# A change to a kernel

A Trainium2 kernel in raw Bass. Each change is traced through the code before it is run; then its result is given, and at the end why.

## The inputs

The reference program's inputs, by name, type and shape:

~~~text
L0_attn_x: float32 [8, 512, 128]
L0_attn_w_qkv: float32 [128, 384]
L0_attn_w_out: float32 [128, 128]
L0_attn_b_out: float32 [128]
L0_ffn_w_gate: float32 [352, 128]
L0_ffn_w_up: float32 [352, 128]
L0_ffn_w_down: float32 [128, 352]
L1_attn_Wq: float32 [128, 128]
L1_attn_bq: float32 [128]
L1_attn_Wk: float32 [128, 128]
L1_attn_bk: float32 [128]
L1_attn_Wv: float32 [128, 128]
L1_attn_bv: float32 [128]
L1_attn_Wo: float32 [128, 128]
L1_attn_bo: float32 [128]
L1_ffn_Wr1: float32 [128, 32]
L1_ffn_br1: float32 [32]
L1_ffn_Wr2: float32 [32, 8]
L1_ffn_br2: float32 [8]
L1_ffn_Ws1: float32 [128, 512]
L1_ffn_bs1: float32 [512]
L1_ffn_Ws2: float32 [512, 128]
L1_ffn_bs2: float32 [128]
L1_ffn_We1: float32 [8, 128, 512]
L1_ffn_be1: float32 [8, 512]
L1_ffn_We2: float32 [8, 512, 128]
L1_ffn_be2: float32 [8, 128]
~~~

## The kernel

This version passes the check below. Parts that the changes do not touch are left out, as marked.

~~~python
import concourse.bass as bass
from concourse import mybir
from concourse.alu_op_type import AluOpType as ALU
from contextlib import ExitStack
FP32 = mybir.dt.float32
BF16 = mybir.dt.bfloat16
I32 = mybir.dt.int32
U32 = mybir.dt.uint32
ACT = mybir.ActivationFunctionType
AX = mybir.AxisListType
P = 128
B, T = 8, 512
NT = T // P
NH, HD = 16, 8
NP = 3
HALF = 64
EARLY = 4
VW = HD + 1
HG = 4
F0 = 352
FC = [(0, 128), (128, 128), (256, 96)]
QB = 16
E, FE = 8, 512
EC = FE // P
EPS = 1e-5
SCALE = 1.0 / float(HD) ** 0.5
SLOTS = 16
NEX = 2
NMX = 3
TWO_ONES = 1.0 + 127 * 2.0 ** -16
TS = 256
CAP = B * T + TS
ROWS = E * CAP
XW = P + 2
PLANE = B * T + 1
TILE_SLOTS = (9, 11, 13, 15)
AHEAD = len(TILE_SLOTS)
FIRST_UNITS, FIRST_NEXT = 12, 6
FIRST_SHIFT = 3
NTILE = 2 * B * T // TS + E - 1
NFULL = -(-(2 * (B - 1) * T - E * (TS - 1)) // TS)
WROW = FE + EC * P + EC + P
NW, NX, NRES = 4, 4, 4
LAST = B - 1
def head(g, j):
    return (g // 2 * HG + j) * 2 + g % 2
def main_rows(u):
    return slice(u * HALF, u * HALF + HALF)
def rest_rows(u):
    return slice(HALF - HD, HALF) if u else slice(HALF, HALF + HD)
def max_row(u, a):
    return HALF - HD - 2 + a if u else HALF + HD + a
def score_rows(u):
    return slice(0, P) if u else slice(0, HALF + HD + 2)
def phase(l, b):
    if l == 0:
        return max(0, 2 * b - 1)
    return 2 * b + 2 if b < LAST else 2 * B - 1
class Banks:
    def __init__(self, n):
        self.n = n
        self.place = {}
    def take(self, name):
        self.place[name] = len(self.place)
        return self.at(name)
    def at(self, name):
        i = self.place[name]
        return i % self.n, i // self.n
def two_layers(nc, x, w_qkv, w_out0, b_out0, w_gate, w_up, w_down, wqT, wkT, wvT, woT, bq, bk, bv, bo,
               wr1, br1, wr2, br2, w1s, b1s, w2s, b2s, wmoe, scratch, rest, xsort, y2, base, out):
    ctx = ExitStack()
    with ctx:
        def sb(name, shape, dt=FP32):
            return ctx.enter_context(nc.sbuf_tensor(name, shape, dt))
        def sem(name):
            return ctx.enter_context(nc.semaphore(name))
# ... lines 77 to 91 left out
        iota8, ebase = sb("iota8", [P, E]), sb("ebase", [P, E])
        iota_t, token = sb("iota_t", [P, NTILE]), sb("token", [P, NT])
        minus_half, table_out = sb("minus_half", [P, NT]), sb("table_out", [P, 8 * B + 2 * AHEAD])
        upper_f = sb("upper_f", [P, P])
        upper, ones = sb("upper", [P, P], BF16), sb("ones", [P, P], BF16)
# ... lines 97 to 142 left out
        one8 = sb("one8", [P, E])
        t_exp, t_row = sb("t_exp", [P, NTILE]), sb("t_row", [P, NTILE])
        w_row, x_row = sb("w_row", [P, NTILE], I32), sb("x_row", [P, NTILE], I32)
        end_row = sb("end_row", [P, E], I32)
        plane = [sb("plane0", [P, 2]), sb("plane1", [P, 2])]
        no_token = [sb("no_token0", [P, 2]), sb("no_token1", [P, 2])]
        aside = sb("aside", [P, NTILE, 2])
        y_row = sb("y_row", [P, NTILE, 2], I32)
        spare = [qs[0][:, :, :].rearrange("p h t -> p (h t)").bitcast(FP32), ks[0][:, :, :].rearrange("p h t -> p (h t)").bitcast(FP32)]
        wbuf = [spare[i // 2][:, i % 2 * WROW:(i % 2 + 1) * WROW] for i in range(NW)]
        xg = [spare[i // 2][:, 2 * WROW + i % 2 * 2 * XW:2 * WROW + (i % 2 + 1) * 2 * XW].rearrange("p (h c) -> p h c", c=XW) for i in range(NX)]
        behind_x = 2 * WROW + 4 * XW
        xgT = [spare[i][:, behind_x:behind_x + 2 * P] for i in range(2)]
        yo = [spare[i][:, behind_x + 2 * P:behind_x + 4 * P] for i in range(2)]
        hm = [work[:, 0:EC * TS].rearrange("p (c t) -> p c t", c=EC),
              h_sb[:, :, :].rearrange("p t f -> p (t f)")[:, 0:EC * TS].rearrange("p (c t) -> p c t", c=EC)]
        over_tiles = [spare[i][:, behind_x + 4 * P:behind_x + 4 * P + NTILE * E].rearrange("p (i e) -> p i e", e=E)
                      for i in range(2)]
        after, used = over_tiles
# ... lines 162 to 165 left out
        ring_bank = ctx.enter_context(nc.psum_tensor("ring", [P, 512], FP32))
        acc = ctx.enter_context(nc.psum_tensor("sums", [P, 512], FP32))
        mx = [ctx.enter_context(nc.psum_tensor(f"mx{i}", [P, 2, 512], FP32)) for i in range(NMX)]
# ... lines 169 to 195 left out
        tiles_ready, y_row_ready, ends_ready = sem("tiles_ready"), sem("y_row_ready"), sem("ends_ready")
        w_in = [sem(f"w_in{i}") for i in range(NW)]
        xg_in = [sem(f"xg_in{i}") for i in range(NX)]
        y_out = [sem("y_out0"), sem("y_out1")]
        yb_in, fb_in = [sem(f"yb_in{i}") for i in range(NRES)], [sem(f"fb_in{i}") for i in range(NRES)]
# ... lines 201 to 203 left out
        N_EARLY, N_LATE = 16 * 4, 16 * 6
        N_MAX, N_STACK, N_ROWS = 16 * 2, 16 * 8, 16 * 4
        def wait(eng, s, value):
            if value > 0:
                eng.wait_ge(s, value)
        def ring_read(eng, name):
            eng.wait_ge(ring_free, ring.at(name)[1] + 1)
        def pair_read(eng, name):
            p, before = pairs.at(name)
            eng.wait_ge(mx_free[p], before + 1)
        def slot_of(l, b, k):
            return phase(l, b) * SLOTS + k
        def fp4_piece(n):
            start = n * 3 * P
            return work[:, start:min(start + 3 * P, 6 * P + F0)]
        def fp4_binade(n):
            return ex[:, 0, n, 0:fp4_piece(n).shape[1]]
# ... lines 221 to 231 left out
        def units_b(b, k):
            if b == 0:
                return [(0, 1, SLOTS - FIRST_NEXT + k)] if k < FIRST_NEXT else []
            return [(0, b + 1, k)] if b < LAST else []
        def rows_before(l, b):
            if l == 0:
                return (1, b - 1) if b >= 2 else (0, b)
            return (0, b + 2) if b < LAST else (1, LAST)
        block = ctx.enter_context(nc.Block())
        @block.tensor
        def _(pe):
            def to_ring(name):
                _, before = ring.take(name)
                wait(pe, ring_free, before)
                return ring_bank
            def transpose_tiles(name, src, cols=P):
                bank = to_ring(name)
                for t in range(NT):
                    done = pe.transpose(bank[0:cols, t * P:(t + 1) * P], src(t), ident[:, :])
                done.then_inc(ring_full, 1)
            def product(name, lhsT, rhs, rows=P, width=T):
                bank = to_ring(name)
                pe.matmul(bank[0:rows, 0:width], lhsT, rhs, start=True, stop=True).then_inc(ring_full, 1)
            def token_product(name, src, w, width=P):
                bank = to_ring(name)
                for t in range(NT):
                    done = pe.matmul(bank[:, t * width:(t + 1) * width], src[:, t * P:(t + 1) * P], w, start=True, stop=True)
                done.then_inc(ring_full, 1)
            def to_pair(name):
                p, before = pairs.take(name)
                wait(pe, mx_free[p], before)
                return mx[p], mx_full[p]
            def norm0(b):
                pe.wait_ge(xn_ready[0], b + 1)
                transpose_tiles(("xT0", b), lambda t: xn[0][:, t, :])
            def q0(b):
                ring_read(pe, ("xT0", b))
                product(("q0", b), wqkv_sb[:, 0:P], xnT[0][:, :])
            def k0(b):
                product(("k0", b), wqkv_sb[:, P:2 * P], xnT[0][:, :])
            def v0(b):
                token_product(("v0", b), xnT[0], wqkv_sb[:, 2 * P:3 * P])
            def quantized_x(b):
                pe.wait_ge(xq_ready, b + 1)
                transpose_tiles(("xqT", b), lambda t: xq[:, t, :])
# ... lines 277 to 337 left out
                    pe.wait_ge(rows_in[l][k // 8], (b + 1) * N_ROWS)
                bank, full = to_pair(("E", l, b, k, i))
                for j in range(2):
                    h, t = head(k // NT, 2 * i + j), k % NT
                    r = score_rows(h % 2)
                    done = pe.matmul(bank[:, j, :], ks[l][r, h, t * P:(t + 1) * P], qs[l][r, h, :], start=True, stop=True)
                done.then_inc(full, 1)
            pending = []
            def flush_sums():
                while pending:
                    weighted_sums(*pending.pop())
            def sums_transposed(l, b, t):
                if t == 0:
                    pe.wait_ge(acc_free, 2 * phase(l, b) + 3)
                bank = to_ring(("oT", l, b, t))
                for i in range(4):
                    done = pe.transpose(bank[:, i * P:(i + 1) * P], pv_sb[:, i % 2, (t + i // 2) * P:(t + i // 2 + 1) * P], ident[:, :])
                done.then_inc(ring_full, 1)
            def attention_transposed(l, b):
                ring_read(pe, ("oT", l, b, 2))
                transpose_tiles(("aT", l, b), lambda t: att[:, t, :])
            def attention_out(l, b):
                ring_read(pe, ("aT", l, b))
                token_product(("out", l, b), attT, wo_sb[l][:, :])
            def norm1(b):
                pe.wait_ge(xn_ready[1], b + 1)
                transpose_tiles(("xT1", b), lambda t: xn[1][:, t, 0:P])
            def q1(b):
                ring_read(pe, ("xT1", b))
                product(("q1", b), wq1_sb[:, :], xnT[1][:, :])
            def k1(b):
                product(("k1", b), wk1_sb[:, :], xnT[1][:, :])
            def v1(b):
                token_product(("v1", b), xnT[1], wv1_sb[:, :])
            def router_hidden(b):
                product(("r1", b), wr1_sb[:, :], xnT[1][:, :], rows=32)
            def router_logits(b):
                ring_read(pe, ("r1", b))
                token_product(("lg", b), r1_sb, wr2_sb[:, :], width=E)
            def shared_hidden(b, i):
                bank, full = to_pair(("H", b, i))
                for j in range(2):
                    c = 2 * i + j
                    done = pe.matmul(bank[:, j, :], w1_sb[:, c * P:(c + 1) * P], xnT[1][:, :], start=True, stop=True)
                done.then_inc(full, 1)
            def ranks(b):
                pe.wait_ge(mask_ready, b + 1)
                bank = to_ring(("rank", b))
                flat = mask[:, :, :].rearrange("p t e -> p (t e)")
                n = (NT + 1) * E
                pe.matmul(bank[:, 0:n], upper[:, :], flat, start=True, stop=False)
                for d in range(1, NT + 1):
                    done = pe.matmul(bank[:, d * E:n], ones[:, :], flat[:, 0:n - d * E], start=False, stop=d == NT)
                done.then_inc(ring_full, 1)
            def shared_out(b):
                pair_read(pe, ("H", b, 1))
                bank = to_ring(("o", b))
                for t in range(NT):
                    for c in range(EC):
                        done = pe.matmul(bank[:, t * P:(t + 1) * P], hs[:, c, t * P:(t + 1) * P], w2_sb[:, c, :],
                                         start=c == 0, stop=c == EC - 1)
                done.then_inc(ring_full, 1)
            def tile_in(i):
                pe.wait_ge(xg_in[i % NX], (i // NX + 1) * 16)
                bank = to_ring(("T", i))
                for h in range(2):
                    done = pe.transpose(bank[:, h * P:(h + 1) * P], xg[i % NX][:, h, 0:P], ident[:, :])
                done.then_inc(ring_full, 1)
            def tile_hidden(i):
                pe.wait_ge(w_in[i % NW], (i // NW + 1) * 16)
                ring_read(pe, ("T", i))
                bank, full = to_pair(("TH", i))
                for c in range(EC):
                    done = pe.matmul(bank[:, c // 2, c % 2 * TS:(c % 2 + 1) * TS], wbuf[i % NW][:, c * P:(c + 1) * P], xgT[i % 2],
                                     start=True, stop=True)
                done.then_inc(full, 1)
            def tile_out(i):
                pair_read(pe, ("TH", i))
                bank, full = to_pair(("TO", i))
                for h in range(2):
                    for c in range(EC):
                        done = pe.matmul(bank[:, 0, h * P:(h + 1) * P], hm[i % 2][:, c, h * P:(h + 1) * P],
                                         wbuf[i % NW][:, FE + c * P:FE + (c + 1) * P], start=c == 0, stop=c == EC - 1)
                done.then_inc(full, 1)
            def work_a(b, k, place):
                at = (k, place)
                if b <= LAST:
                    if at == ((0, "d") if b else (SLOTS - FIRST_UNITS, "a")):
                        max_rows(0, b, 1)
                    if at == (11, "a"):
                        ffn_hidden(b, 0)
                    if at == (12, "a"):
                        ffn_hidden(b, 1)
                    if at == (13, "a"):
                        ffn_hidden(b, 2)
                    if at == (14, "a"):
                        ffn_down(b)
                if 1 <= b < LAST:
                    if at == (0, "b"):
                        norm0(b + 1)
                    if at == (2 if b > 1 else 5, "a"):
                        q0(b + 1)
                    if at == (3 if b > 1 else 6, "a"):
                        k0(b + 1)
                if b >= 2:
                    if at == (4, "a"):
                        sums_transposed(1, b - 2, 0)
                    if at == (5, "a"):
                        sums_transposed(1, b - 2, 2)
                    if at == (6, "a"):
                        attention_transposed(1, b - 2)
                    if at == (7, "a"):
                        attention_out(1, b - 2)
                if b >= 1:
                    if at == (8, "d"):
                        v1(b - 1)
                    if b - 1 < LAST:
                        if at == (1, "d"):
                            router_hidden(b - 1)
                        if at == (3, "d"):
                            router_logits(b - 1)
                        if at == (10, "a"):
                            ranks(b - 1)
                    if at == (7, "b"):
                        shared_hidden(b - 1, 0)
                    if at == (8, "b"):
                        shared_hidden(b - 1, 1)
                    if b < B and at == (11 if b == 1 else 9, "a"):
                        max_rows(1, b - 1, 0)
                    if at == (15, "a"):
                        shared_out(b - 1)
            def work_b(b, k, place):
                at = (k, place)
                if b >= 1 and at == (0, "d"):
                    max_rows(1, b - 1, 1)
                if at == (2, "a"):
                    sums_transposed(0, b, 0)
                if at == (3, "a"):
                    sums_transposed(0, b, 2)
                if at == (4, "a"):
                    attention_transposed(0, b)
                if at == (5, "a"):
                    attention_out(0, b)
                if at == (8, "a"):
                    norm1(b)
                if at == (10 if b < LAST else 9, "a"):
                    q1(b)
                if at == ((10, "d") if b < LAST else (10, "a")):
                    k1(b)
                if b + 1 <= LAST:
                    if at == (1, "d"):
                        quantized_x(b + 1)
                    if at == (3, "d"):
                        v0(b + 1)
                    if at == (6, "b"):
                        gate_pair(b + 1, 0)
                    if at == (7, "b"):
                        gate_pair(b + 1, 1)
                    if at == (8, "b"):
                        up_pair(b + 1, 0)
                    if at == (11, "b"):
                        up_pair(b + 1, 1)
                    if at == (9, "a"):
                        max_rows(0, b + 1, 0)
                else:
                    if at == (8, "b"):
                        router_hidden(b)
                    if at == (9, "b"):
                        router_logits(b)
                    if at == (11, "a"):
                        ranks(b)
            def turn_a(b):
                for k in range(SLOTS):
                    if b <= LAST:
                        score_pair(0, b, k, 0)
                    else:
                        flush_sums()
                    work_a(b, k, "a")
                    if b <= LAST:
                        score_pair(0, b, k, 1)
                    work_a(b, k, "b")
                    for unit in units_a(b, k):
                        for i in range(2):
                            maxima(*unit, i)
                    work_a(b, k, "d")
                    flush_sums()
                    if b <= LAST:
                        pending.append((slot_of(0, b, k), 0, b, k))
                    else:
                        tile_step(AHEAD + k)
            def turn_b(b):
                for k in range(SLOTS):
                    if b >= 1:
                        score_pair(1, b - 1, k, 0)
                    else:
                        flush_sums()
                    work_b(b, k, "a")
                    if b >= 1:
                        score_pair(1, b - 1, k, 1)
                    work_b(b, k, "b")
                    for unit in units_b(b, k):
                        for i in range(2):
                            maxima(*unit, i)
# ... lines 541 to 546 left out
            def tile_step(i):
                if i == 0:
                    tile_in(0)
                if i + 1 < NTILE:
                    tile_in(i + 1)
                if i < NTILE:
                    tile_hidden(i)
                if i >= 1:
                    tile_out(i - 1)
# ... lines 556 to 602 left out
            turn_a(B)
            for k in range(SLOTS, NTILE + 1 - AHEAD):
                if k == 20:
                    max_rows(1, LAST, 0)
                for unit in units_a(B, k):
                    for i in range(2):
                        maxima(*unit, i)
                tile_step(AHEAD + k)
            max_rows(1, LAST, 1)
            for k in range(SLOTS):
                score_pair(1, LAST, k, 0)
                score_pair(1, LAST, k, 1)
                flush_sums()
                pending.append((slot_of(1, LAST, k), 1, LAST, k))
            flush_sums()
            sums_transposed(1, LAST, 0)
            sums_transposed(1, LAST, 2)
            attention_transposed(1, LAST)
            attention_out(1, LAST)
        @block.scalar
        def _(act):
            def from_ring(name):
                act.wait_ge(ring_full, ring.at(name)[1] + 1)
                return ring_bank
            def from_pair(name):
                p, before = pairs.at(name)
                act.wait_ge(mx_full[p], before + 1)
                return mx[p], mx_free[p]
            def copy_out(name, dst, rows=P, width=T):
                bank = from_ring(name)
                act.copy(dst, bank[0:rows, 0:width]).then_inc(ring_free, 1)
            def values0(b):
                bank = from_ring(("v0", b))
                wait(act, pv_done, slot_of(0, b - 1, SLOTS) if b else 0)
                act.copy(vs[0][:, :, :, VW:VW + HD].rearrange("p t h d -> p (t h) d"),
                         bank[:, :].rearrange("p (n d) -> p n d", d=HD)).then_inc(ring_free, 1)
            def qk_out(l, b, m):
                s = phase(l, b)
                wait(act, p3_ready, s)
                wait(act, early_out, s * N_EARLY)
                wait(act, late_out, s * N_LATE)
                bank = from_ring((f"q{l}" if m == 0 else f"k{l}", b))
                if l == 0:
                    act.copy(parts[:, 0, m, :], bank[:, :]).then_inc(first_ready, 1)
                    act.copy(qk_f[:, m, :], bank[:, :]).then_inc(ring_free, 1)
                else:
                    act.activation(parts[:, 0, m, :], bank[:, :], ACT.Identity, bias=bqk_sb[:, m:m + 1]).then_inc(first_ready, 1)
                    act.activation(qk_f[:, m, :], bank[:, :], ACT.Identity, bias=bqk_sb[:, m:m + 1]).then_inc(ring_free, 1)
            def load_table(function, n):
                act.activation(table_out[:, n:n + 1], minus_half[:, 0:1], function)
            def gates(b, i):
                if b >= 1:
                    load_table(ACT.Silu, 8 * b + 2 * i)
                bank, free = from_pair(("gate", b, i))
                act.activation(h_sb[:, 2 * i:2 * i + 2, :], bank[:, :, 0:F0], ACT.Silu).then_inc(free, 1)
                if b >= 1:
                    load_table(ACT.Exp, 8 * b + 2 * i + 1)
            def shared_hidden(b, i):
                load_table(ACT.Silu, 8 * b + 4 + 2 * i)
                bank, free = from_pair(("H", b, i))
                c = 2 * i
                act.activation(hs[:, c, :], bank[:, 0, :], ACT.Silu, bias=b1_sb[:, c:c + 1])
                act.activation(hs[:, c + 1, :], bank[:, 1, :], ACT.Silu, bias=b1_sb[:, c + 1:c + 2]).then_inc(free, 1)
                if b < LAST:
                    load_table(ACT.Exp, 8 * b + 5 + 2 * i)
            def exponentials(l, b, k, i):
                s = slot_of(l, b, k)
                if i == 0:
                    wait(act, pv_done, s - NEX + 1)
                bank, free = from_pair(("E", l, b, k, i))
                act.activation(ex[:, s % NEX, 2 * i:2 * i + 2, :], bank[:, :, :], ACT.Exp, scale=SCALE).then_inc(free, 1)
            def sums_out(l, b, n):
                act.wait_ge(pv_done, slot_of(l, b, 8 * n + 8))
                act.copy(pv_sb[:, n, :], acc[:, :]).then_inc(acc_free, 1)
            def max_rows(l, b, half):
                layer, batches = rows_before(l, b)
                wait(act, rows_in[layer][half], batches * N_ROWS)
                bank = from_ring(("m", l, b, half))
                act.copy(nm_hl[:, half, 0, :], bank[0:NH // 2, :]).then_inc(high_ready, 1)
            def router_hidden(b):
                bank = from_ring(("r1", b))
                act.activation(r1_sb[:, :], bank[0:32, :], ACT.Relu, bias=br1_sb[:, 0:1]).then_inc(ring_free, 1)
            def router_exp(b):
                act.wait_ge(lgd_ready, b + 1)
                act.activation(le[:, :, :], le[:, :, :], ACT.Exp).then_inc(le_ready, 1)
            def router_tanh(b):
                act.wait_ge(gd_ready, b + 1)
                act.activation(e2[:, :], e2[:, :], ACT.Tanh, scale=0.25).then_inc(e2_ready, 1)
            def tile_hidden(i):
                bank, free = from_pair(("TH", i))
                for c in range(EC):
                    done = act.activation(hm[i % 2][:, c, :], bank[:, c // 2, c % 2 * TS:(c % 2 + 1) * TS], ACT.Silu,
                                          bias=wbuf[i % NW][:, FE + EC * P + c:FE + EC * P + c + 1])
                done.then_inc(free, 1)
            def work_a(b, k, place):
                at = (k, place)
                if b >= 2 and at == (1, "a"):
                    sums_out(1, b - 2, 1)
                if b <= LAST:
                    if at == (9, "a"):
                        sums_out(0, b, 0)
                    if at == ((0, "d") if b else (SLOTS - FIRST_UNITS, "a")):
                        max_rows(0, b, 1)
                    if at == (11, "a"):
                        copy_out(("hT", b, 0), hqT[:, 0, :])
                    if at == (12, "a"):
                        copy_out(("hT", b, 1), hqT[:, 1, :])
                    if at == (13, "a"):
                        copy_out(("hT", b, 2), hqT[0:FC[2][1], 2, :], rows=FC[2][1])
                if 1 <= b < LAST:
                    if at == (0, "b"):
                        copy_out(("xT0", b + 1), xnT[0][:, :])
                    if at == (2 if b > 1 else 5, "a"):
                        qk_out(0, b + 1, 0)
                    if at == (3 if b > 1 else 6, "a"):
                        qk_out(0, b + 1, 1)
                if b >= 2:
                    if at == (6, "a"):
                        copy_out(("aT", 1, b - 2), attT[:, :])
                if b >= 1:
                    if b - 1 < LAST:
                        if at == (1, "d"):
                            router_hidden(b - 1)
                        if at == (4, "b"):
                            router_exp(b - 1)
                        if at == (9, "b"):
                            router_tanh(b - 1)
                    if at == (7, "b"):
                        shared_hidden(b - 1, 0)
                    if at == (8, "b"):
                        shared_hidden(b - 1, 1)
                    if b < B and at == (11 if b == 1 else 9, "a"):
                        max_rows(1, b - 1, 0)
            def work_b(b, k, place):
                at = (k, place)
                if at == (1, "a"):
                    sums_out(0, b, 1)
                if b >= 1 and at == (9, "a"):
                    sums_out(1, b - 1, 0)
                if b >= 1 and at == (0, "d"):
                    max_rows(1, b - 1, 1)
                if b + 1 <= LAST and at == (3, "d"):
                    values0(b + 1)
                if at == (4, "a"):
                    copy_out(("aT", 0, b), attT[:, :])
                if at == (8, "a"):
                    copy_out(("xT1", b), xnT[1][:, :])
                if at == (10 if b < LAST else 9, "a"):
                    qk_out(1, b, 0)
                if at == ((10, "d") if b < LAST else (10, "a")):
                    qk_out(1, b, 1)
                if b + 1 <= LAST:
                    if at == (1, "d"):
                        copy_out(("xqT", b + 1), xqT[:, :])
                    if at == (6, "b"):
                        gates(b + 1, 0)
                    if at == (7, "b"):
                        gates(b + 1, 1)
                    if at == (9, "a"):
                        max_rows(0, b + 1, 0)
                else:
                    if at == (8, "b"):
                        router_hidden(b)
                    if at == (10, "b"):
                        router_exp(b)
                    if at == (11, "b"):
                        router_tanh(b)
            def turn_a(b):
                for k in range(SLOTS):
                    if b <= LAST:
                        exponentials(0, b, k, 0)
                    work_a(b, k, "a")
                    if b <= LAST:
                        exponentials(0, b, k, 1)
                    work_a(b, k, "b")
                    work_a(b, k, "d")
                    if b > LAST:
                        tile_hidden(AHEAD + k)
            def turn_b(b):
                for k in range(SLOTS):
                    if b >= 1:
                        exponentials(1, b - 1, k, 0)
                    work_b(b, k, "a")
                    if b >= 1:
                        exponentials(1, b - 1, k, 1)
                    work_b(b, k, "b")
                    work_b(b, k, "d")
                    if b == LAST and k in TILE_SLOTS:
                        load_table(ACT.Silu, 8 * B + 2 * TILE_SLOTS.index(k))
                        tile_hidden(TILE_SLOTS.index(k))
                        load_table(ACT.Exp, 8 * B + 2 * TILE_SLOTS.index(k) + 1)
            act.wait_ge(consts_set, 1)
            for a, w in ((0, w_gate), (3, w_up)):
                for c, (f, n) in enumerate(FC):
                    act.dma_start(work[0:n, (a + c) * P:(a + c + 1) * P], w[f:f + n, :]).then_inc(fp4_in, 16)
            act.dma_start(work[:, 6 * P:6 * P + F0], w_down).then_inc(fp4_in, 16)
            copy_out(("xT0", 0), xnT[0][:, :])
            qk_out(0, 0, 0)
            qk_out(0, 0, 1)
            act.wait_ge(vec_set, 1)
            values0(0)
            copy_out("wg", wgT[:, :], width=F0)
            copy_out(("xqT", 0), xqT[:, :])
            copy_out(("xT0", 1), xnT[0][:, :])
            gates(0, 0)
            gates(0, 1)
            qk_out(0, 1, 0)
            qk_out(0, 1, 1)
            copy_out("wu", wuT[:, :], width=F0)
            bank = from_ring("wd")
            act.copy(wdT[:, 0:2, :], bank[:, 0:2 * P].rearrange("p (c n) -> p c n", c=2))
            act.copy(wdT[0:FC[2][1], 2, :], bank[0:FC[2][1], 2 * P:3 * P]).then_inc(ring_free, 1)
            max_rows(0, 0, 0)
            act.wait_ge(weights_in, 16 * N_WEIGHT_DMAS)
            for b in range(B):
                turn_a(b)
                turn_b(b)
            turn_a(B)
            for k in range(SLOTS, NTILE + 1 - AHEAD):
                if k == 20:
                    max_rows(1, LAST, 0)
                if AHEAD + k < NTILE:
                    tile_hidden(AHEAD + k)
            max_rows(1, LAST, 1)
            for k in range(SLOTS):
# ... lines 828 to 834 left out
        def _(dve):
            def from_ring(name):
                dve.wait_ge(ring_full, ring.at(name)[1] + 1)
                return ring_bank
            def from_pair(name):
                p, before = pairs.at(name)
                dve.wait_ge(mx_full[p], before + 1)
                return mx[p], mx_free[p]
# ... lines 843 to 856 left out
            def split_second(l, b):
                dve.wait_ge(first_ready, 2 * phase(l, b) + 2)
                ring_read(dve, (f"k{l}", b))
                dve.tensor_tensor(qk_f[:, :, :], qk_f[:, :, :], parts[:, 0, :, :], ALU.subtract)
            def split_third():
                dve.drain()
                dve.tensor_copy(parts[:, 1, :, :], qk_f[:, :, :]).then_inc(qk_split, 1)
# ... lines 864 to 869 left out
            def quantize_maxima(src, n):
                s3 = src.rearrange("p (k q) -> p k q", q=QB)
                dve.tensor_reduce(amax[:, 0:n // QB], s3, AX.X, ALU.max, apply_absolute_value=True)
# ... lines 873 to 880 left out
            def per_block(a, n):
                return a[:, 0:n // QB].unsqueeze(2).broadcast_to([P, n // QB, QB])
            def quantize_scaled(dst, src, n):
                s3, d3 = src.rearrange("p (k q) -> p k q", q=QB), dst.rearrange("p (k q) -> p k q", q=QB)
                dve.drain()
                dve.tensor_tensor(d3, s3, per_block(qrs, n), ALU.mult)
            def quantize_binades(dst, n, e2d):
                dve.drain()
                return dve.tensor_scalar(e2d.bitcast(I32), dst.bitcast(I32), 0x7F800000, None, ALU.bitwise_and)
# ... lines 890 to 918 left out
            def ffn_up(b, i):
                pair_read(dve, ("gate", b, i))
                bank, free = from_pair(("up", b, i))
                h = h_sb[:, 2 * i:2 * i + 2, :]
                dve.tensor_tensor(h, h, bank[:, :, 0:F0], ALU.mult).then_inc(free, 1)
            def ffn_down(b):
                bank = from_ring(("down", b))
                dve.wait_ge(acc0_ready, b + 1)
                a = acc0[:, b % 2, :, :].rearrange("p t c -> p (t c)")
                dve.tensor_tensor(a, a, bank[:, :], ALU.add).then_inc(ring_free, 1)
            def maxima(l, b, u, i):
                g, t = u // NT, u % NT
                bank, free = from_pair(("M", l, b, u, i))
                h = 4 * g + 2 * i
                dve.tensor_reduce(nm[l][:, t, h:h + 2], bank[:, :, :], AX.X, ALU.max, negate=True).then_inc(free, 1)
            def max_rows(l, b, half):
                bank = from_ring(("m", l, b, half))
                dve.wait_ge(high_ready, row_sets.at((l, b, half))[1] + 1)
                dve.tensor_tensor(nm_hl[:, half, 1, :], bank[0:NH // 2, :], nm_hl[:, half, 0, :], ALU.subtract).then_inc(ring_free, 1)
# ... lines 938 to 980 left out
            def router_weights(b):
                dve.wait_ge(e2_ready, b + 1)
                dve.tensor_scalar(tg[:, b, 0, :], e2[:, :], 0.5, 0.5, ALU.mult, ALU.add)
                dve.tensor_scalar(tg[:, b, 1, :], e2[:, :], -0.5, 0.5, ALU.mult, ALU.add)
# ... lines 985 to 996 left out
            def shared_out(b):
                bank = from_ring(("o", b))
                dve.wait_ge(macc_ready, b + 1)
                m = macc[:, b % 2, :, :].rearrange("p t c -> p (t c)")
                dve.tensor_tensor(m, m, bank[:, :], ALU.add).then_inc(ring_free, 1)
            def tile_table(part):
                columns = slice(0, NFULL) if part == 0 else slice(NFULL, NTILE)
                n = columns.stop - columns.start
                number = iota_t[:, 0:n]
                behind, steps = after[:, 0:n, :], used[:, 0:n, :]
                expert, row = t_exp[:, columns], t_row[:, columns]
                def over(a):
                    return a[:, :].unsqueeze(1).broadcast_to([P, n, E])
# ... lines 1010 to 1062 left out
            def tile_in(i):
                bank = from_ring(("T", i))
                dve.tensor_copy(xgT[i % 2], bank[:, 0:TS]).then_inc(ring_free, 1)
                dve.tensor_scalar(plane[i % 2][:, :], xg[i % NX][:, :, P + 1], t_exp[:, i:i + 1], float(PLANE), ALU.not_equal, ALU.mult)
                dve.scalar_tensor_tensor(no_token[i % 2][:, :], xg[i % NX][:, :, P], 0.0, aside[:, i, :], ALU.is_equal, ALU.mult)
                dve.drain()
                dve.tensor_tensor(plane[i % 2][:, :], plane[i % 2][:, :], xg[i % NX][:, :, P], ALU.add)
                dve.drain()
                dve.tensor_tensor(y_row[:, i, :], plane[i % 2][:, :], no_token[i % 2][:, :], ALU.add).then_inc(y_row_ready, 1)
            def tile_out(i):
                bank, free = from_pair(("TO", i))
                wait(dve, y_out[i % 2], i // 2 * 32)
                bias = wbuf[i % NW][:, WROW - P:WROW]
                dve.tensor_tensor(yo[i % 2].rearrange("p (h c) -> p h c", c=P), bank[:, 0, 0:TS].rearrange("p (h c) -> p h c", c=P),
                                  bias.unsqueeze(1).broadcast_to([P, 2, P]), ALU.add).then_inc(free, 1)
            def tile_step(i):
                if i == 0:
                    tile_in(0)
                if i + 1 < NTILE:
                    tile_in(i + 1)
                if i >= 1:
                    tile_out(i - 1)
# ... lines 1085 to 1198 left out
            def turn_a(b):
                for k in range(SLOTS):
# ... lines 1201 to 1208 left out
                    if b > LAST:
                        tile_step(AHEAD + k)
            def turn_b(b):
                for k in range(SLOTS):
# ... lines 1213 to 1278 left out
            turn_a(B)
            for k in range(SLOTS, NTILE + 1 - AHEAD):
                if k == 20:
                    max_rows(1, LAST, 0)
                for unit in units_a(B, k):
                    for i in range(2):
                        maxima(*unit, i)
                tile_step(AHEAD + k)
            max_rows(1, LAST, 1)
            for b in range(B):
# ... lines 1289 to 1293 left out
        def _(pool):
# ... lines 1295 to 1310 left out
            def residual0(b):
                if b >= 2:
                    ring_read(pool, ("out", 0, b - 2))
                pool.tensor_tensor(acc0[:, b % 2, :, :], x_sb[:, :, :], bo_sb[0][:, :].unsqueeze(1).broadcast_to([P, NT, P]),
                                   ALU.add).then_inc(acc0_ready, 1)
            def residual1(b):
                if b >= 2:
                    pool.wait_ge(base_out, 16 * (b - 1))
                pool.tensor_tensor(macc[:, b % 2, :, :], x1[:, :, :], bo_sb[1][:, :].unsqueeze(1).broadcast_to([P, NT, P]),
                                   ALU.add).then_inc(macc_ready, 1)
# ... lines 1321 to 1329 left out
            def third_part(l, b):
                pool.wait_ge(qk_split, phase(l, b) + 1)
                for m in range(2):
                    done = pool.tensor_tensor(parts[:, 2, m, :], qk_f[:, m, :], parts[:, 1, m, :], ALU.subtract)
                done.then_inc(p3_ready, 1)
            def per_block(a, n):
                return a[:, 0:n // QB].unsqueeze(2).broadcast_to([P, n // QB, QB])
# ... lines 1337 to 1344 left out
            def round_x(b):
                pool.wait_ge(xq_scaled, b + 1)
                round_and_scale(xq[:, :, :].rearrange("p t c -> p (t c)"), T, binade[:, 0:T], qsc[0], xq_ready, 3 * b + 3 if b else 1)
            def round_h(b, i):
                pool.wait_ge(h_scaled, 2 * b + i + 1)
                round_and_scale(h_sb[:, 2 * i:2 * i + 2, :].rearrange("p t f -> p (t f)"), 2 * F0, binade[:, :], qsc[i], h_ready, 3 * b + 4 + i)
            def round_weights(n):
                pool.wait_ge(fp4_scaled, n + 1)
                w = fp4_piece(n)
                round_and_scale(w, w.shape[1], fp4_binade(n), qsc[1 + n], fp4_done, n + 1 if n else 0)
# ... lines 1355 to 1377 left out
            def set_ones(l):
                for n, (rows, first, value) in enumerate([(qs[l][0:HALF], 1, 0.0), (ks[l][0:32], 1, 0.0),
                                                          (ks[l][32:HALF], 1, TWO_ONES), (ks[l][HALF:HALF + 32], 0, TWO_ONES)]):
                    pool.memset(rows[:, first:NH:2, :].bitcast(FP32), value).then_inc(ones_set, 1)
                    pool.wait_ge(ones_set, l * 4 + n + 1)
# ... lines 1383 to 1391 left out
            pool.iota(ebase[:, :], pattern=[[CAP, E]], base=0, channel_multiplier=0, allow_small_or_imprecise_dtypes=True)
            pool.iota(iota_t[:, :], pattern=[[1, NTILE]], base=0, channel_multiplier=0, allow_small_or_imprecise_dtypes=True)
            pool.iota(aside[:, :, :], pattern=[[2 * TS, NTILE], [2 * P, 2]], base=2 * PLANE, channel_multiplier=2,
                      allow_small_or_imprecise_dtypes=True)
            pool.iota(token[:, :], pattern=[[P, NT]], base=0, channel_multiplier=1,
# ... lines 1397 to 1439 left out
            scatter(LAST)
            for i in range(NTILE):
                scatter_results(i)
            for i in range(NRES):
                pool.wait_ge(result_out[i], 16 * (B // NRES))
        @block.sync
        def _(sp):
            def load_x(b):
                if b >= 1:
                    sp.wait_ge(acc0_ready, b)
                    sp.wait_ge(xn_ready[0], b)
                sp.dma_start(x_sb[:, :, :], x[b].rearrange("(t p) c -> p t c", p=P)).then_inc(x_in, 16)
            def by_row(l, b, m):
                return scratch[b % 2, l, m].rearrange("h (d n) t -> (h d) n t", n=8)
            def store_early(l, b):
                sp.wait_ge(qk_split, phase(l, b) + 1)
                q, k = by_row(l, b, 0), by_row(l, b, 1)
                for i in range(2):
                    sp.dma_start(q[:, 2 * i:2 * i + 2, :], parts[:, i:i + 1, 0, :].broadcast_to([P, 2, T])).then_inc(early_out, 16)
                    sp.dma_start(k[:, 2 * i:2 * i + 2, :], parts[:, 0:2, 1, :]).then_inc(early_out, 16)
            def store_late(l, b):
                sp.wait_ge(p3_ready, phase(l, b) + 1)
                q, k = by_row(l, b, 0), by_row(l, b, 1)
                sp.dma_start(q[:, 4:6, :], parts[:, 0:2, 0, :]).then_inc(late_out, 16)
                sp.dma_start(q[:, 6:8, :], parts[:, 2:3, 0, :].broadcast_to([P, 2, T])).then_inc(late_out, 16)
                sp.dma_start(k[:, 4:6, :], parts[:, 2:3, 1, :].broadcast_to([P, 2, T])).then_inc(late_out, 16)
                sp.dma_start(k[:, 6:8, :], parts[:, 0:2, 1, :]).then_inc(late_out, 16)
                for m in range(2):
                    sp.dma_start(rest[b % 2, l, m].rearrange("h d t -> (h d) t"), parts[:, NP - 1, m, :]).then_inc(late_out, 16)
            def load_max(l, b, groups=range(4)):
                sp.wait_ge(early_out, (phase(l, b) + 1) * N_EARLY)
                for g in groups:
                    if b >= 1:
                        p, before = pairs.at(("M", l, b - 1, g * NT + NT - 1, 1))
                        sp.wait_ge(mx_full[p], before + 1)
                    for m, dst in ((0, qm[l]), (1, km[l])):
                        src = scratch[b % 2, l, m, 4 * g:4 * g + 4].rearrange("h (d n) t -> (h d) n t", n=8)
                        sp.dma_start(dst[:, g, :], src[:, 0:EARLY, :]).then_inc(max_in[l][g], 16)
            def load_stacks(l, b, half):
                if half == 0:
                    sp.wait_ge(late_out, (phase(l, b) + 1) * N_LATE)
                if b >= 1:
                    sp.wait_ge(pv_done, slot_of(l, b - 1, 8 * half + 8))
                for m, dst in ((1, ks[l]), (0, qs[l])):
                    for u in range(2):
                        heads = slice(half * 8 + u, half * 8 + 8, 2)
                        sp.dma_start(dst[main_rows(u), heads, :], scratch[b % 2, l, m, heads].rearrange("h r t -> r h t")).then_inc(stack_in[l][half], 16)
                        sp.dma_start(dst[rest_rows(u), heads, :], rest[b % 2, l, m, heads].rearrange("h d t -> d h t")).then_inc(stack_in[l][half], 16)
            def load_rows(l, b, half):
                ring_read(sp, ("m", l, b, half))
                for a in range(2):
                    for u in range(2):
                        r = max_row(u, a)
                        sp.dma_start(qs[l][r:r + 1, half * 8 + u:half * 8 + 8:2, :], nm_hl[u:NH // 2:2, half, a, :]).then_inc(rows_in[l][half], 16)
            def clear_behind(e):
                end = sp.value_load(end_row[0:1, e:e + 1], min_val=0, max_val=ROWS - TS)
                sp.dma_start(xsort[bass.ds(end, TS), :].rearrange("(h p) c -> p h c", p=P), zeros).then_inc(zero_out, 16)
            def fetch_weights(i):
                first = sp.value_load(w_row[0:1, i:i + 1], min_val=0, max_val=(E - 1) * P)
                if i >= NW:
                    pair_read(sp, ("TO", i - NW))
                sp.dma_start(wbuf[i % NW], wmoe[bass.ds(first, P), :]).then_inc(w_in[i % NW], 16)
            def fetch_tokens(i):
                first = sp.value_load(x_row[0:1, i:i + 1], min_val=0, max_val=ROWS - TS)
                if i >= NX:
                    sp.wait_ge(ring_full, ring.at(("T", i - NX))[1] + 1)
                    sp.wait_ge(y_row_ready, i - NX + 1)
                sp.dma_start(xg[i % NX], xsort[bass.ds(first, TS), :].rearrange("(h p) c -> p h c", p=P)).then_inc(xg_in[i % NX], 16)
            def store_base(b):
                ring_read(sp, ("out", 1, b))
                sp.dma_start(base[b].rearrange("(t p) c -> p t c", p=P), macc[:, b % 2, :, :]).then_inc(base_out, 16)
            def load_results(b):
                wait(sp, summed, b - NRES + 1)
                for c in range(2):
                    first = c * PLANE + 1 + b * T
                    sp.dma_start(yb[b % NRES][:, c, :, :], y2[first:first + T, :].rearrange("(t p) c -> p t c", p=P)).then_inc(yb_in[b % NRES], 16)
            def load_base(b):
                wait(sp, result_out[b % NRES], 16 * (b // NRES))
                sp.wait_ge(base_out, 16 * (b + 1))
                sp.dma_start(fb[b % NRES], base[b].rearrange("(t p) c -> p t c", p=P)).then_inc(fb_in[b % NRES], 16)
            def store_result(b):
                if b < LAST:
                    sp.wait_ge(summed, b + 1)
                else:
                    ring_read(sp, ("out", 1, b))
                src = fb[b % NRES] if b < LAST else macc[:, LAST % 2, :, :]
                sp.dma_start(out[b].rearrange("(t p) c -> p t c", p=P), src).then_inc(result_out[b % NRES], 16)
            load_x(0)
            sp.dma_start(wqkv_sb[:, :], w_qkv).then_inc(qkv0_in, 16)
            for dst, src in [(wo_sb[0][:, :], w_out0), (wo_sb[1][:, :], woT),
                             (bo_sb[0][:, :], b_out0.partition_broadcast(P)), (bo_sb[1][:, :], bo.partition_broadcast(P)),
                             (wq1_sb[:, :], wqT), (wk1_sb[:, :], wkT), (wv1_sb[:, :], wvT),
                             (bqk_sb[:, 0:1], bq.rearrange("(p a) -> p a", a=1)),
                             (bqk_sb[:, 1:2], bk.rearrange("(p a) -> p a", a=1)),
                             (bv_sb[:, :], bv.partition_broadcast(P)),
                             (wr1_sb[:, :], wr1), (br1_sb[:, :], br1.rearrange("(p a) -> p a", a=1)),
                             (wr2_sb[:, :], wr2), (br2_sb[:, :], br2.partition_broadcast(P)),
                             (w1_sb[:, :], w1s), (b1_sb[:, :], b1s), (w2_sb[:, :, :], w2s), (b2_sb[:, :], b2s.partition_broadcast(P))]:
                sp.dma_start(dst, src).then_inc(weights_in, 16)
            load_x(1)
            store_early(0, 0)
            load_max(0, 0)
            store_late(0, 0)
            sp.wait_ge(ones_set, 4)
            load_stacks(0, 0, 0)
            load_stacks(0, 0, 1)
            load_x(2)
            store_early(0, 1)
            load_max(0, 1, [0])
            load_rows(0, 0, 0)
            load_max(0, 1, [1])
            store_late(0, 1)
            load_max(0, 1, [2, 3])
            load_rows(0, 0, 1)
            for b in range(B + 1):
                if 1 <= b <= LAST:
                    load_rows(0, b, 1)
                if 2 <= b <= LAST:
                    load_stacks(1, b - 1, 1)
                if b == 1:
                    load_stacks(1, 0, 1)
                if 1 <= b and b + 2 <= LAST:
                    load_x(b + 2)
                if 1 <= b and b + 1 <= LAST:
                    store_early(0, b + 1)
                    load_max(0, b + 1)
                    store_late(0, b + 1)
                if b > LAST:
                    continue
                if b >= 2:
                    store_base(b - 2)
                if b >= 1:
                    load_rows(1, b - 1, 0)
                if b + 1 <= LAST:
                    load_stacks(0, b + 1, 0)
                if b >= 1:
                    load_rows(1, b - 1, 1)
                if b + 1 <= LAST:
                    load_stacks(0, b + 1, 1)
                if b + 1 <= LAST:
                    load_rows(0, b + 1, 0)
                if b == LAST:
                    sp.wait_ge(tiles_ready, 1)
                    fetch_weights(0)
                    sp.wait_ge(scattered, 16 * 8 * LAST)
                    fetch_tokens(0)
                    fetch_tokens(1)
                    for i in range(1, NW):
                        fetch_weights(i)
                    for i in range(2, NX + 1):
                        fetch_tokens(i)
                    fetch_weights(NW)
                store_early(1, b)
                load_max(1, b)
                if b == LAST:
                    for i in (1, 2):
                        fetch_tokens(NX + i)
                        fetch_weights(NW + i)
                store_late(1, b)
                if b == 0:
                    sp.wait_ge(ones_set, 8)
                load_stacks(1, b, 0)
            for i in range(NX + 3, NTILE):
                if i == AHEAD + 4:
                    sp.wait_ge(ends_ready, 1)
                    for e in range(E):
                        clear_behind(e)
                if i == AHEAD + 8:
                    load_stacks(1, LAST, 1)
                if i == AHEAD + 12:
                    store_base(LAST - 1)
                if i == AHEAD + 23:
                    load_rows(1, LAST, 0)
                if i == NFULL - 1:
                    sp.wait_ge(tiles_ready, 2)
                if i == NFULL:
                    sp.wait_ge(zero_out, 16 * E)
                    sp.wait_ge(scattered, 16 * 8 * B)
                fetch_tokens(i)
                fetch_weights(i)
            load_rows(1, LAST, 1)
            sp.wait_ge(y_out[0], 32 * ((NTILE + 1) // 2))
            sp.wait_ge(y_out[1], 32 * (NTILE // 2))
            for b in range(B):
                if b >= NRES:
                    store_result(b - NRES)
                load_results(b)
                if b < NRES:
                    load_base(b)
            for b in range(NRES, B):
                if b < LAST:
                    load_base(b)
            for b in range(B - NRES, LAST):
                store_result(b)
            store_result(LAST)
def kernel(**inputs):
    import numpy as np
    import concourse.bacc as bacc
    from concourse.bass_utils import run_bass_kernel_spmd
    def a(name):
        return np.asarray(inputs[name])
    w1 = a("L1_ffn_We1")
    w2 = a("L1_ffn_We2").reshape(E, EC, P, P).transpose(0, 2, 1, 3).reshape(E, P, EC * P)
    b1 = a("L1_ffn_be1").reshape(E, EC, P).transpose(0, 2, 1)
    arrays = {
        "x": a("L0_attn_x"),
        "w_qkv": a("L0_attn_w_qkv"), "w_out0": a("L0_attn_w_out"), "b_out0": a("L0_attn_b_out"),
        "w_gate": a("L0_ffn_w_gate"), "w_up": a("L0_ffn_w_up"), "w_down": a("L0_ffn_w_down"),
        "wqT": a("L1_attn_Wq").T, "wkT": a("L1_attn_Wk").T, "wvT": a("L1_attn_Wv").T, "woT": a("L1_attn_Wo").T,
        "bq": a("L1_attn_bq"), "bk": a("L1_attn_bk"), "bv": a("L1_attn_bv"), "bo": a("L1_attn_bo"),
        "wr1": a("L1_ffn_Wr1"), "br1": a("L1_ffn_br1"), "wr2": a("L1_ffn_Wr2"), "br2": a("L1_ffn_br2"),
        "w1s": a("L1_ffn_Ws1"), "b1s": a("L1_ffn_bs1").reshape(EC, P).T,
        "w2s": a("L1_ffn_Ws2").reshape(EC, P, P).transpose(1, 0, 2),
        "b2s": a("L1_ffn_bs2"),
        "wmoe": np.concatenate([w1, w2, b1, np.broadcast_to(a("L1_ffn_be2")[:, None, :], (E, P, P))], axis=2).reshape(E * P, WROW),
    }
    arrays = {name: np.ascontiguousarray(v) for name, v in arrays.items()}
    nc = bacc.Bacc("TRN2", target_bir_lowering=False, num_devices=1)
    args = {name: nc.dram_tensor(name, v.shape, FP32, kind="ExternalInput").ap() for name, v in arrays.items()}
    scratch = nc.dram_tensor("scratch", (2, 2, 2, NH, HALF, T), BF16, kind="Internal").ap()
    rest = nc.dram_tensor("rest", (2, 2, 2, NH, HD, T), BF16, kind="Internal").ap()
    xsort = nc.dram_tensor("xsort", (ROWS, XW), FP32, kind="Internal").ap()
    y2 = nc.dram_tensor("y2", (3 * PLANE + 2 * NTILE * TS, P), FP32, kind="Internal").ap()
    base = nc.dram_tensor("base", (B, T, P), FP32, kind="Internal").ap()
    out = nc.dram_tensor("out", (B, T, P), FP32, kind="ExternalOutput").ap()
    two_layers(nc, **args, scratch=scratch, rest=rest, xsort=xsort, y2=y2, base=base, out=out)
    r = run_bass_kernel_spmd(nc, [arrays], core_ids=[0])
    return r.results[0]["out"]
~~~

## The check

Each version is built for the chip and then run in the instruction-level simulator with its race detector on. The run must end, and the outputs must be finite and agree with the reference within bounds. A version can fail by a data race, a semaphore race, a deadlock, NaN or inf, wrong values, a read of memory that it has not written, or a refusal by the build. The simulator fills memory that was never written with NaN and refuses most reads of bytes that still belong to an earlier tile.

## Change 1, to the kernel above

~~~diff
--- before.py
+++ after.py
@@ -435,9 +435,9 @@
                 if 1 <= b < LAST:
                     if at == (0, "b"):
                         norm0(b + 1)
-                    if at == (2 if b > 1 else 5, "a"):
+                    if at == (4 if b > 1 else 5, "d"):
                         q0(b + 1)
-                    if at == (3 if b > 1 else 6, "a"):
+                    if at == (6 if b > 1 else 7, "d"):
                         k0(b + 1)
                 if b >= 2:
                     if at == (4, "a"):
@@ -712,9 +712,9 @@
                 if 1 <= b < LAST:
                     if at == (0, "b"):
                         copy_out(("xT0", b + 1), xnT[0][:, :])
-                    if at == (2 if b > 1 else 5, "a"):
+                    if at == (4 if b > 1 else 5, "d"):
                         qk_out(0, b + 1, 0)
-                    if at == (3 if b > 1 else 6, "a"):
+                    if at == (6 if b > 1 else 7, "d"):
                         qk_out(0, b + 1, 1)
                 if b >= 2:
                     if at == (6, "a"):
@@ -1588,25 +1588,35 @@
                         fetch_weights(i)
                     for i in range(2, NX + 1):
                         fetch_tokens(i)
+                    fetch_tokens(NX + 1)
                     fetch_weights(NW)
+                    fetch_tokens(NX + 2)
+                    fetch_weights(NW + 1)
                 store_early(1, b)
+                if b == LAST:
+                    fetch_tokens(NX + 3)
+                    fetch_weights(NW + 2)
                 load_max(1, b)
                 if b == LAST:
-                    for i in (1, 2):
-                        fetch_tokens(NX + i)
-                        fetch_weights(NW + i)
+                    fetch_tokens(NX + 4)
+                    fetch_weights(NW + 3)
                 store_late(1, b)
+                if b == LAST:
+                    fetch_weights(NW + 4)
                 if b == 0:
                     sp.wait_ge(ones_set, 8)
-                load_stacks(1, b, 0)
-            for i in range(NX + 3, NTILE):
-                if i == AHEAD + 4:
+                if b < LAST:
+                    load_stacks(1, b, 0)
+            for i in range(NX + 5, NTILE):
+                if i == AHEAD + 6:
+                    load_stacks(1, LAST, 0)
+                if i == AHEAD + 12:
                     sp.wait_ge(ends_ready, 1)
                     for e in range(E):
                         clear_behind(e)
                 if i == AHEAD + 8:
                     load_stacks(1, LAST, 1)
-                if i == AHEAD + 12:
+                if i == AHEAD + 14:
                     store_base(LAST - 1)
                 if i == AHEAD + 23:
                     load_rows(1, LAST, 0)
~~~

### Trace

1. The hunks in order.
   - PE `work_a`: `q0(b+1)` moves from (2,"a") to (4,"d") for b>1 and from (5,"a") to (5,"d") for b=1. `k0(b+1)` moves from (3,"a") to (6,"d"), and from (6,"a") to (7,"d"). This touches the ring bank and `ring_full`/`ring_free`.
   - ACT `work_a`: `qk_out(0,b+1,0/1)` gets the same places. This touches `parts`, `qk_f` and `first_ready`.
   - SP at b=LAST: `fetch_tokens` 5 to 8 and `fetch_weights` 4 to 8 are spread around `store_early`, `load_max` and `store_late`. `load_stacks(1,LAST,0)` leaves this place.
   - SP final loop: it starts at NX+5=9. `load_stacks(1,LAST,0)` comes at i=10, `clear_behind` moves from i=8 to i=16, and `store_base(6)` moves from i=16 to i=18.

2. Does the ring order on ACT still match the order in which PE takes it? For b>1 the printed PE order is xT0 (0b), max rows (0d), r1 (1d), lg (3d), oT0 (4a), q0 (4d), oT2 (5a), aT (6a), k0 (6d), out (7a), v1 (8d). ACT runs xT0 (0b), max rows (0d), r1 (1d), q0 (4d), aT (6a), k0 (6d). ACT's order is a subsequence of PE's. For b=1, PE has r1 (1d), lg (3d), q0 (5d), k0 (7d), v1 (8d), and ACT has r1, q0, k0. They agree. For b=LAST neither move is active.

3. Does `xnT[0]` live long enough? `copy_out(("xT0", b + 1), xnT[0][:, :])` is at (0,"b"). `q0` does `ring_read(pe, ("xT0", b))` with its argument b+1, so the copy is complete. `k0` follows `q0` on PE, and `v0(b+1)` runs in `turn_b` at (3,"d"). The next xT0 copy is in the following `turn_a`, behind `v0` in ring order. No reader is overtaken.

4. Do ACT's waits in `qk_out` point backwards? With b=2, `phase(0,3)` = 5, so ACT waits `p3_ready` ≥ 5, `early_out` ≥ 320 and `late_out` ≥ 480. These are the stores of phases 0 to 4, the last being `phase(1,1)` = 4, which SP issues in iteration 1. ACT waits for them later than before, and the stores do not depend on this turn's q0. Closed.

5. Can DVE stall the new places? `split_second` waits `first_ready` ≥ 2·phase+2 and reads k0's ring turn, and both now come at 6d or 7d. Whether DVE has a place for `split_second` in `work_a` is left out. If it stood ahead of DVE's read of oT0 or oT2, PE could not reach k0. The printed lines do not show that. The b=1 place of k0 was already slot 6, and an unconditional DVE place would lie at or after it. What remains at b=1 is 6a to 7d. Up to 7d, PE fills pair banks for E and H (freed by ACT) and for M (freed by DVE). How many M units lie in that stretch is also left out. This stays an open risk without a shown cycle.

6. Does each later consumer still get its data in time? `store_early(0,b+1)` waits `qk_split`, and `load_max(0,b+1)` feeds maxima in `turn_b(b)`, 8 or more slots after k0. PE waits by semaphore. A late load costs time only, unless SP blocks something that k0 needs. In iteration b, SP runs `load_rows(0,b,1)` and `load_stacks(1,b-1,1)` ahead of `store_early(0,b+1)`. After it come `store_base(b-2)` and `load_rows(1,b-1,0)`, whose row is at slot 9 or 11, after k0. Nothing printed between slots 4 and 7 needs those later SP items.

7. Does the new SP fetch order form a cycle? The steps run as follows.
   - Step 0 (slot 9): T0, T1, TH0.
   - Step 1 (11): T2, TH1, TO0.
   - Step 2 (13): T3, TH2, TO1.
   - Step 3 (15): T4, TH3, TO2.
   - Steps 4 and 5 are in `turn_a(B)` at k=0 and k=1.

   Tokens 0 to 4 and weights 0 to 3 carry no tile-recycle wait except token 4, which waits for T0. Token 5 waits for T1 and `y_row_ready` ≥ 2. Weights 4 wait for TO0. Token 6 waits for T2, and weights 5 for TO1. Step 2 needs token 3 and weights 2, which are already issued.

8. Is anything before slot 13 waiting on the delayed `store_early(1,7)`? Its data is phase 15, the last phase. `qk_out` never waits for 16·N_EARLY. Scores in `turn_b(7)` are of batch 6, and max and score reads of batch 7 come in `turn_a(B)` and later. No printed line depends on it earlier.

9. The remaining fetches at LAST: token 7 waits for T3, and weights 6 for TO2, which is step 3 with token 4 and weights 3. `load_max(1,7)` is then issued. Its wait on `("M", 1, 6, ..., 1)` concerns earlier maxima. Token 8 waits for T4, and weights 7 for TO3. Step 4 needs token 5 and weights 4, both issued, and any batch-7 maxima ahead of it have `load_max` already issued. After `store_late`, weights 8 wait for TO4, which is step 5 with token 6 and weights 5. At i=9, token 9 waits for T5, and weights 9 for TO5, which is step 6 with token 7 and weights 6. No cycle. Tokens 0 to 8 and weights 0 to 8 are each issued once, and the loop goes on from 9.

10. Is buffer reuse still ordered? Token 8 overwrites `xg[0]` only after T4's transpose is complete and `y_row_ready` ≥ 5, so both readers are done. Weights 8 overwrite `wbuf[0]` after TO4's pair is freed, which follows PE's reads, ACT's bias read and DVE's bias read. PE waited `w_in[0]` ≥ 32 before that, so the third increment stands alone. The Trainium skill's DMA page warns about two DMAs in flight on one semaphore, and here each slot has its own.

11. Is the move of `load_stacks(1,LAST,0)` safe? At i=10 it waits `pv_done` ≥ 14·16+8 = 232, the first half of (1,6). Weights 9 already needed step 6, so this is long met. `late_out` ≥ 16·96 was issued before. Half 1 follows at i=12, and the rows at i=27 go to partitions 54–55 and 72–73, disjoint from the main and rest rows. The scores of (1,LAST) run after all tiles.

12. Does the late clear come in time? NTILE = 39 and NFULL = ceil((7168−2040)/256) = 21. The clear is issued at i=16, and at i=21 SP waits `zero_out` ≥ 128 before any tail tile. Fetches 9 to 20 are full tiles of the first seven batches, ahead of the final end rows. If Pool's unseen `scatter(LAST)` waited for the zeros, DVE's `tile_out(2)` would already hold up weights 6, ahead of the clear in the old order too. The lifetime of `zeros` is not printed.

13. Is `store_base(6)` late? It reads `macc[:,0]`, which no later residual rewrites: `residual1(7)` uses slot 1 and needs only `base_out` ≥ 96. `load_base(6)` comes after the loop with `base_out` ≥ 112. Closed.

14. Weighing: no printed line gives a race or a cycle. The riskiest new access is weights 8 into `wbuf[0]`, closed by `pair_read(sp, ("TO", i - NW))`. The one unclosed doubt is whether DVE has an unseen place for `split_second` in `work_a`, which could make a deadlock. The forecast is a pass, with deadlock as the alternative.

Verdict before the run: it passes the check (chance of passing: 73 in 100).

### Result

The version passed the check.

## Why change 1 passed

A near version deadlocked:

~~~text
DeadlockException: Deadlock detected!
simulate(): machine quiescent with 17 timeline(s) still parked — deadlock:
  core 0 I-11609: parked on SemWait { wait: SyncWait { sync_type: semaphore, id: 103, ant_name: Some("mx_full0"), wait_mode: sem_ge_imm, wait_value: Some(343), wait_reg: None }, receive_overhead_ns: 11 }
  core 0 I-12997: parked on SemWait { wait: SyncWait { sync_type: semaphore, id: 106, ant_name: Some("mx_free0"), wait_mode: sem_ge_imm, wait_value: Some(343), wait_reg: None }, receive_overhead_ns: 8 }
[cut]
~~~

From that version to this one:

~~~diff
--- before.py
+++ after.py
@@ -436,7 +436,7 @@
                     if at == (0, "b"):
                         norm0(b + 1)
-                    if at == (2 if b > 1 else 5, "a"):
+                    if at == (4 if b > 1 else 5, "d"):
                         q0(b + 1)
-                    if at == (3 if b > 1 else 6, "a"):
+                    if at == (6 if b > 1 else 7, "d"):
                         k0(b + 1)
                 if b >= 2:
@@ -713,7 +713,7 @@
                     if at == (0, "b"):
                         copy_out(("xT0", b + 1), xnT[0][:, :])
-                    if at == (2 if b > 1 else 5, "a"):
+                    if at == (4 if b > 1 else 5, "d"):
                         qk_out(0, b + 1, 0)
-                    if at == (3 if b > 1 else 6, "a"):
+                    if at == (6 if b > 1 else 7, "d"):
                         qk_out(0, b + 1, 1)
                 if b >= 2:
@@ -1594,12 +1594,14 @@
                     fetch_weights(NW + 1)
                 store_early(1, b)
-                load_max(1, b)
                 if b == LAST:
                     fetch_tokens(NX + 3)
                     fetch_weights(NW + 2)
-                store_late(1, b)
+                load_max(1, b)
                 if b == LAST:
                     fetch_tokens(NX + 4)
                     fetch_weights(NW + 3)
+                store_late(1, b)
+                if b == LAST:
+                    fetch_weights(NW + 4)
                 if b == 0:
                     sp.wait_ge(ones_set, 8)
~~~

The change starts the last loop at `range(NX + 5, NTILE)`, that is at 9, so tiles 0 to 8 must be fetched by hand. The added `fetch_weights(NW + 4)` supplies weights 8.

The near version lacks that line. PE's `tile_hidden(8)` waits `w_in[0]` ≥ 48, but weights 0 and 4 give only 32. Weights 12 would be the next increment. SP does not reach them: its `fetch_weights(11)` waits, through `pair_read`, for TO7, which PE issues after `tile_hidden(8)` in the same step.

The message fits. `mx_full0` and `mx_free0` both wait for 343, which is one pair use: likely DVE's `tile_out(7)` and SP's `pair_read`. By count, 1006 uses besides the tile steps precede `turn_a(B)`, 7 belong to steps 0 to 3 and 8 to steps 4 to 7. With two maxima units, TO7 is number 1026 = 3·342, bank 0. The cut message names neither wait's owner, and the units are not printed.

The rule comes from the code: each buffer's semaphore counts every fetch. The `q0`/`k0` slots of the near version also stand in the kernel before the change, which passed with them.

On a chip. No chip run of this version is shown, and a pass in the simulator leaves that open.

The trace in hindsight. The forecast was right. Step 9 decided it, with "Tokens 0 to 8 and weights 0 to 8 are each issued once", exactly what the near version breaks. Step 10 adds the count: weights 8 are the third increment of `w_in[0]`. Step 14 names weights 8 as the riskiest access, but for buffer reuse; the near version shows the omission of the fetch.

Step 5 rested on left-out lines and a guess about DVE's place for `split_second`; the pass settles that doubt for this run. Step 12 left the lifetime of `zeros` and Pool's `scatter` unseen, and the pass shows no fault there in the simulator.

To carry over. When prefetches move out of a loop and its start index rises, list every index for each fetched operand separately. Then compare the count on each buffer's semaphore with the consumer's wait, since one skipped index can close a cycle through the recycle wait.
